# A change to a kernel

A Trainium2 kernel in Tile for eight cores. Each change is traced through the code before it is run; then its result is given, and at the end why.

## The inputs

From the reference program:

~~~python
kernel_name = 'mk_decoder_preln_d1_seqx_r4_8a57bb'
~~~

The reference program's inputs, by name, type and shape, before any split over the cores:

~~~text
x: bfloat16 [8, 100, 512]
ctx_2048: bfloat16 [8, 361, 512]
L0_attn_w_qkv: bfloat16 [1536, 512]
L0_attn_b_qkv: bfloat16 [1536]
L0_attn_w_out: bfloat16 [512, 512]
L0_attn_b_out: bfloat16 [512]
L0_xattn_Wq: bfloat16 [512, 512]
L0_xattn_bq: bfloat16 [512]
L0_xattn_Wk: bfloat16 [512, 512]
L0_xattn_bk: bfloat16 [512]
L0_xattn_Wv: bfloat16 [512, 512]
L0_xattn_bv: bfloat16 [512]
L0_xattn_Wo: bfloat16 [512, 512]
L0_xattn_bo: bfloat16 [512]
L0_ffn_gate_w: bfloat16 [8, 512]
L0_ffn_gate_b: bfloat16 [8]
L0_ffn_W1: bfloat16 [8, 256, 512]
L0_ffn_W2: bfloat16 [8, 512, 256]
L0_ffn_W3: bfloat16 [8, 256, 512]
L0_ffn_Ws1: bfloat16 [256, 512]
L0_ffn_Ws2: bfloat16 [512, 256]
L0_ffn_Ws3: bfloat16 [256, 512]
~~~

## The kernel

This version passes the check below.

~~~python
import math
import concourse.bass as bass
import concourse.tile as tile
from concourse import mybir
from concourse.kernels.custom_comms.operand import DstId, remote_transfer
from concourse.libnrt import (
    TRN2_NUM_CORES_PER_NODE,
    PhysicalAddress,
    get_dma_mask_from_physical,
    logical_to_physical_core_id,
)
BF = mybir.dt.bfloat16
F32 = mybir.dt.float32
ALU = mybir.AluOpType
ACT = mybir.ActivationFunctionType
AX = mybir.AxisListType
ET = mybir.EngineType
T = 100
C = 361
CP = 363
D = 512
E = 8
NEG = -1.0e30
EPS = 1e-5
LIMIT = 1.0e17
SC = 1.0 / math.sqrt(32.0)
KC = [(0, 121), (121, 120), (241, 120)]
BAT = ("core_a", "core_b", "hbm")
def input_shard_spec():
    return {"x": (BAT, None, None), "ctx_2048": (BAT, None, None)}
def gather_to_rank0(tc, everyA, everyB, mine):
    n = TRN2_NUM_CORES_PER_NODE
    def phys(lg, node4):
        return logical_to_physical_core_id(lg, node4, trn_type="TRN2")
    alike = all(phys(lg, 0) == phys(lg, 1) for lg in range(n))
    with tc.collective(replica_groups=[list(range(8))], shared_outs=[everyA[:], everyB[:]], sems=2) as cc:
        for arm in tc.SwitchCoreId([ET.Pool], n=n if alike else 4 * n):
            lg = arm.logical % n
            rank = lg % 8
            ids = [phys(lg - rank + r, arm.node_id_4) for r in range(8)]
            masks = [get_dma_mask_from_physical(p, ids[0]) for p in ids]
            pa = PhysicalAddress.from_phys(ids[0])
            cc.remote_dma_fused(
                [
                    remote_transfer(
                        dst_ids=[DstId(rid=pa.rid, pnc=pa.pnc)],
                        dma_engine_mask=masks[rank],
                        remote_sem=cc.sems[rank // 4].sem,
                        src=mine[:],
                        dst=(everyA, everyB)[rank // 4][:, rank % 4, :],
                    )
                ]
            )
            if rank == 0:
                for h, dst in enumerate((everyA, everyB)):
                    n_eng = sum(bin(m).count("1") for m in masks[4 * h : 4 * h + 4])
                    cc.wait_inc(cc.sems[h], n_eng, acquire=[dst[:]])
def kernel(tc, ins, outs):
    nc = tc.nc
    out = outs[0]
    ins = {k: (v[:] if len(v.shape) == 1 else v[:, :] if len(v.shape) == 2 else v[:, :, :]) for k, v in ins.items()}
    with (
        tc.sbuf_pool(name="w", bufs=1) as wp,
        tc.sbuf_pool(name="sb", bufs=1) as sb,
        tc.sbuf_pool(name="rot", bufs=2) as rot,
        tc.psum_pool(name="ps", bufs=1) as ps,
    ):
        ops = []
        def at(t, fn):
            ops.append((t, len(ops), fn))
        cnt = [0]
        def bk(shape, dt=F32):
            return pst("b", shape, dt, 6)
        def pst(tag, shape, dt=F32, bufs=1):
            cnt[0] += 1
            return ps.tile(shape, dt, name=f"{tag}{cnt[0]}", tag=tag, bufs=bufs)
        def mm(o, l, r, st, sp=False):
            nc.tensor.matmul(o, lhsT=l, rhs=r, start=st, stop=sp, skip_group_check=True)
        def rg(t, g):
            return t[32 * g : 32 * g + 32]
        def wtile(name, rows, cols):
            return wp.tile([128, cols // 128, rows], BF, name=name)
        P = {}
        with tc.manual_schedule(engines={ET.PE, ET.Activation, ET.DVE, ET.Pool, ET.SP}):
            x = sb.tile([T, D], BF, name="x")
            nc.sync.dma_start(out=x[:], in_=ins["x"][0])
            def wT(name, src, rows, cols, eng=nc.sync):
                t = wtile(name, rows, cols)
                eng.dma_start_transpose(out=t[:], in_=src)
                return t
            wk = wT("wk", ins["L0_attn_w_qkv"][512:1024, :], 512, 512)
            nc.scalar.preload_act_table_set("natural_log_exp_and_others")
            wq = wT("wq", ins["L0_attn_w_qkv"][0:512, :], 512, 512)
            ctx = sb.tile([121, 3, D], BF, name="ctx")
            wv = wT("wv", ins["L0_attn_w_qkv"][1024:1536, :], 512, 512)
            wo = wT("wo", ins["L0_attn_w_out"], 512, 512)
            xk = wT("xk", ins["L0_xattn_Wk"], 512, 512)
            xq = wT("xq", ins["L0_xattn_Wq"], 512, 512)
            xv = wT("xv", ins["L0_xattn_Wv"], 512, 512)
            xo = wT("xo", ins["L0_xattn_Wo"], 512, 512)
            ws1 = wT("ws1", ins["L0_ffn_Ws1"], 256, 512)
            ws3 = wT("ws3", ins["L0_ffn_Ws3"], 256, 512)
            ws2 = wT("ws2", ins["L0_ffn_Ws2"], 512, 256)
            w1, w3, w2, w2n = {}, {}, {}, {}
            order = [nc.alloc_registers(f"order{k}", engines=[ET.SP]) for k in range(E)]
            nsp = nc.alloc_registers("n_sp", engines=[ET.SP])
            def slot_load(k):
                e = bass.ds(P["order", k], 1)
                if k >= 3:
                    w2n[k] = wp.tile([128, 4, 256], BF, name=f"w2n_{k}")
                    nc.sync.dma_start(out=w2n[k][:], in_=ins["L0_ffn_W2"][e].rearrange("a (c p) i -> p (a c) i", p=128))
                w1[k] = wT(f"w1_{k}", ins["L0_ffn_W1"][e].rearrange("a i d -> (a i) d"), 256, 512)
                w3[k] = wT(f"w3_{k}", ins["L0_ffn_W3"][e].rearrange("a i d -> (a i) d"), 256, 512)
                if k < 3:
                    w2[k] = wT(f"w2_{k}", ins["L0_ffn_W2"][e].rearrange("a d i -> (a d) i"), 512, 256)
            ident = sb.tile([128, 128], BF, name="ident")
            nc.gpsimd.memset(ident[:], 1.0)
            nc.gpsimd.affine_select(
                out=ident[:], in_=ident[:], compare_op=ALU.is_equal, fill=0.0, base=0,
                pattern=[[-1, 128]], channel_multiplier=1,
            )
            ones = sb.tile([128, 128], BF, name="ones")
            nc.vector.memset(ones[:], 1.0)
            zeros = sb.tile([128, D], BF, name="zeros")
            nc.vector.memset(zeros[:], 0.0)
            B1 = sb.tile([128, D], BF, name="B1")
            nc.vector.memset(B1[:], 0.0)
            B = sb.tile([128, D], BF, name="B")
            nc.vector.memset(B[:], 0.0)
            gb = sb.tile([128, E], BF, name="gb")
            nc.gpsimd.dma_start(out=gb[:], in_=ins["L0_ffn_gate_b"].partition_broadcast(128))
            iop = sb.tile([128, 1], mybir.dt.int32, name="iop")
            nc.gpsimd.iota(iop[:], pattern=[[0, 1]], base=0, channel_multiplier=1)
            nc.gpsimd.dma_start(out=B1[0:3, :], in_=ins["L0_attn_b_qkv"].rearrange("(a n) -> a n", a=3))
            nc.gpsimd.dma_start(out=B1[3:4, :], in_=ins["L0_attn_b_out"].rearrange("(a n) -> a n", a=1))
            mkq = sb.tile([T, T], BF, name="mkq")
            nc.gpsimd.memset(mkq[:], 0.0)
            nc.gpsimd.affine_select(
                out=mkq[:], in_=mkq[:], compare_op=ALU.is_ge, fill=NEG, base=0,
                pattern=[[1, T]], channel_multiplier=-1,
            )
            ctxT = sb.tile([128, 4, CP], BF, name="ctxT")
            hot32 = sb.tile([128, T], BF, name="hot32")
            mine = sb.tile([128, D], BF, name="mine")
            everyA = sb.tile([128, 4, D], BF, name="everyA")
            everyB = sb.tile([128, 4, D], BF, name="everyB")
            gw = sb.tile([8, D], BF, name="gw")
            def ctxload(j):
                o, n = KC[j]
                nc.gpsimd.dma_start(out=ctx[0:n, j, :], in_=ins["ctx_2048"][0, o : o + n, :])
            def bload(row, nm):
                nc.gpsimd.dma_start(out=B[row : row + 1, :], in_=ins[nm].rearrange("(a n) -> a n", a=1))
            bload(5, "L0_xattn_bo")
            nc.gpsimd.memset(hot32[:], 0.0)
            nc.gpsimd.memset(hot32[32:33, :], 1.0)
            ctxload(0)
            bload(32, "L0_xattn_bq")
            nc.gpsimd.memset(mine[:], 0.0)
            ctxload(1)
            nc.gpsimd.memset(ctxT[:, :, 241:242], 0.0)
            nc.gpsimd.memset(ctxT[:, :, 362:363], 0.0)
            ctxload(2)
            nc.gpsimd.dma_start(out=gw[:], in_=ins["L0_ffn_gate_w"])
            bvB = sb.tile([121, D], BF, name="bvB")
            bm4 = sb.tile([128, 4], F32, name="bm4")
            nc.vector.tensor_reduce(
                out=bm4[:], in_=ident[:].rearrange("p (g c) -> p g c", g=4), axis=AX.X, op=ALU.add
            )
            bm = sb.tile([128, 4, T], BF, name="bm")
            nc.vector.tensor_copy(out=bm[:], in_=bm4[:].unsqueeze(2).to_broadcast([128, 4, T]))
            sel8 = sb.tile([128, 8, 128], BF, name="sel8")
            nc.vector.tensor_copy(out=sel8[:], in_=ident[:, 0:8].unsqueeze(2).to_broadcast([128, 8, 128]))
            gtop = sb.tile([128, E], F32, name="gtop")
            gidx = sb.tile([128, E], mybir.dt.uint32, name="gidx")
            gidf = sb.tile([128, E], F32, name="gidf")
            iopf = sb.tile([128, 1], F32, name="iopf")
            gcan = sb.tile([128, E], F32, name="gcan")
            gnf = sb.tile([128, 1], F32, name="gnf")
            gn = sb.tile([128, 1], mybir.dt.int32, name="gn")
            selE = sb.tile([128, E], BF, name="selE")
            def experts_order():
                nc.vector.max(out=gtop[:], in_=gb[:])
                nc.vector.tensor_scalar(
                    out=gcan[:], in0=gtop[:], scalar1=1.01, scalar2=gtop[:, 1:2], op0=ALU.add, op1=ALU.is_ge
                )
                nc.vector.tensor_reduce(out=gnf[:], in_=gcan[:], axis=AX.X, op=ALU.add)
                nc.vector.tensor_copy(out=gn[:], in_=gnf[:])
                nc.vector.max_index(out=gidx[:], in_max=gtop[:], in_values=gb[:])
            at(5.5, experts_order)
            def slot_sel():
                nc.gpsimd.tensor_copy(out=gidf[:], in_=gidx[:])
                nc.gpsimd.tensor_copy(out=iopf[:], in_=iop[:])
                nc.gpsimd.tensor_scalar(out=selE[:], in0=gidf[:], scalar1=iopf[:], scalar2=None, op0=ALU.is_equal)
            at(11.0, slot_sel)
            at(11.1, lambda: (nc.gpsimd.memset(everyA[:], 0.0), nc.gpsimd.memset(everyB[:], 0.0)))
            at(11.2, lambda: nc.gpsimd.dma_start(out=bvB[:], in_=ins["L0_xattn_bv"].partition_broadcast(121)))
            nreg = nc.alloc_registers("n", engines=[ET.PE, ET.Activation, ET.DVE, ET.Pool, ET.SP])
            by_eng = {r.engine: r for r in nreg}
            def n_load(eng):
                nc.reg_load(by_eng[eng], gn[0:1, 0:1])
            at(5.6, lambda: n_load(ET.Activation))
            at(21.99, lambda: n_load(ET.PE))
            at(15.35, lambda: n_load(ET.DVE))
            at(15.2, lambda: n_load(ET.Pool))
            def sp_regs():
                nc.reg_load([next(iter(r)) for r in order], gidx[0:1, 0:8])
                n_load(ET.SP)
                for k in range(E):
                    P["order", k] = nc.snap(order[k], engines=[ET.SP], donate=True, min_val=0, max_val=E - 1)
                slot_load(0)
                slot_load(1)
            at(10.0, sp_regs)
            st = sb.tile([T, 6], F32, name="st")
            mv = sb.tile([T, 2], F32, name="mv")
            l1 = sb.tile([T, 1], F32, name="l1")
            rs1 = sb.tile([T, 1], F32, name="rs1")
            xn = sb.tile([T, D], BF, name="xn")
            xT = sb.tile([128, 4, T], BF, name="xT")
            def f():
                nc.vector.bn_stats(out=st[:], in_=x[:])
                nc.vector.bn_aggr(out=mv[:], in_=st[:])
                nc.scalar.activation(l1[:], mv[:, 1:2], ACT.Ln, bias=EPS)
                nc.scalar.activation(rs1[:], l1[:], ACT.Exp, scale=-0.5)
                nc.vector.tensor_scalar(
                    out=xn[:], in0=x[:], scalar1=mv[:, 0:1], scalar2=rs1[:], op0=ALU.subtract, op1=ALU.mult
                )
                for hf in range(2):
                    pt = bk([128, 2, T], BF)
                    for k in range(2):
                        kk = 2 * hf + k
                        nc.tensor.transpose(pt[:, k, :], xn[:, 128 * kk : 128 * kk + 128], ident[0:T, 0:T])
                    if hf:
                        nc.scalar.copy(xT[:, 2:4], pt[:])
                    else:
                        nc.vector.tensor_copy(out=xT[:, 0:2], in_=pt[:])
            at(2.2, f)
            def warm(n, w=400):
                if "warm" not in P:
                    P["warm"] = pst("y", [128, D])
                for _ in range(n):
                    mm(P["warm"][:, 0:w], zeros[:, 0:128], zeros[:, 0:w], True, True)
            def warmb(n, w=400):
                p = bk([128, D])
                for _ in range(n):
                    mm(p[:, 0:w], zeros[:, 0:128], zeros[:, 0:w], True, True)
            at(21.85, lambda: warmb(2))
            at(21.95, lambda: warmb(1, 100))
            at(22.03, lambda: warmb(7))
            at(0.5, lambda: warm(7))
            at(2.15, lambda: warm(1))
            qz = sb.tile([128, 4, 4, T], BF, name="qz")
            kT = sb.tile([128, 4, T], BF, name="kT")
            pT = sb.tile([T, 4, 4, T], BF, name="pT")
            v = sb.tile([T, D], BF, name="v")
            def kproj():
                pk = bk([128, 4, T])
                for c in range(4):
                    for k in range(4):
                        mm(pk[:, c, :], wk[:, k, 128 * c : 128 * c + 128], xT[:, k, :], k == 0, k == 3)
                nc.scalar.copy(kT[:], pk[:])
            def qproj(c):
                pq = bk([128, T])
                for k in range(4):
                    mm(pq[:], wq[:, k, 128 * c : 128 * c + 128], xT[:, k, :], k == 0)
                mm(pq[:], B1[:, 128 * c : 128 * c + 128], sel8[:, 0, 0:T], False, True)
                masked(qz[:, c], pq, c == 1)
            def masked(dst, p, on_act):
                if on_act:
                    for g in range(4):
                        nc.scalar.activation(dst[:, g, :], p[:], ACT.Copy, scale=bm4[:, g : g + 1])
                else:
                    nc.vector.tensor_tensor(
                        out=dst, in0=p[:].unsqueeze(1).to_broadcast([128, 4, T]), in1=bm[:], op=ALU.mult
                    )
            def sview(c):
                return P["s", c][:]
            def smask(c):
                P["s", c] = bk([T, 4, T])
                mm(sview(c), ident[0:T, 0:T], mkq[:].unsqueeze(1).to_broadcast([T, 4, T]), True)
            def sself(c):
                mm(sview(c), kT[:, c, :], qz[:, c], False, True)
                nc.scalar.activation(pT[:, c], sview(c), ACT.Exp, scale=SC)
            def vproj(hf):
                cs = slice(256 * hf, 256 * hf + 256)
                p = bk([T, 256])
                for i in range(4):
                    mm(p[:], xT[:, i, :], wv[:, i, cs], i == 0)
                mm(p[:], sel8[:, 2, 0:T], B1[:, cs], False, True)
                if hf:
                    nc.vector.tensor_copy(out=v[:, cs], in_=p[:])
                else:
                    nc.scalar.copy(v[:, cs], p[:])
            at(2.0, lambda: smask(0))
            at(2.1, lambda: smask(1))
            at(4.8, kproj)
            at(5.70, lambda: qproj(0))
            at(5.80, lambda: qproj(1))
            at(5.90, lambda: qproj(2))
            at(6.00, lambda: sself(0))
            at(6.10, lambda: qproj(3))
            at(6.15, lambda: smask(2))
            at(6.20, lambda: sself(1))
            at(6.25, lambda: smask(3))
            at(6.40, lambda: sself(2))
            at(6.50, lambda: sself(3))
            at(6.60, lambda: vproj(0))
            at(6.70, lambda: vproj(1))
            def f():
                XT = P["XT"] = pst("xt", [128, 4, T])
                for o in range(4):
                    mm(XT[:, o, :], x[:, 128 * o : 128 * o + 128], ident[0:T, 0:T], o == 0)
            at(4.85, f)
            at(4.86, lambda: [mm(P["XT"][:, o, :], B1[:, 128 * o : 128 * o + 128], sel8[:, 3, 0:T], False) for o in range(4)])
            aT = sb.tile([128, 4, T], BF, name="aT")
            gx = sb.tile([128, 2, 5], F32, name="gx")
            def guard(i):
                nc.vector.tensor_reduce(
                    out=gx[:, 1, i : i + 1], in_=P["rg", i][:].rearrange("p a t -> p (a t)"), axis=AX.X, op=ALU.min
                )
            def recip(p, on_act, i):
                S = P["S", p]
                w = 1 if i > 2 else 2
                r = P["r", p] = P["rg", i] = rot.tile([128, w, T], F32, name=f"r{i}", bufs=1)
                if on_act:
                    lr = rot.tile([128, w, T], F32, name=f"lr{w}")
                    nc.scalar.activation(lr[:], S[:], ACT.Ln)
                    nc.scalar.activation(r[:], lr[:], ACT.Exp, scale=-1.0, accum_out=gx[:, 0, i : i + 1])
                else:
                    nc.vector.reciprocal(r[:], S[:])
            def nmul(p, dst):
                cs = slice(2 * p, 2 * p + 2) if dst is aT or p == 0 else slice(p + 1, p + 2)
                nc.vector.tensor_tensor(
                    out=dst[:, cs, :], in0=P["U", p][:], in1=P["r", p][:], op=ALU.mult
                )
            def sum1(c):
                if c % 2 == 0:
                    P["S", c // 2] = bk([128, 2, T])
                for g in range(4):
                    mm(rg(P["S", c // 2], g)[:, c % 2, :], ones[0:T, 0:32], pT[:, c, g, :], True, True)
            def pv1(c):
                if c % 2 == 0:
                    P["U", c // 2] = bk([128, 2, T])
                for g in range(4):
                    h = 4 * c + g
                    mm(rg(P["U", c // 2], g)[:, c % 2, :], v[:, 32 * h : 32 * h + 32], pT[:, c, g, :], True, True)
            def out1(c):
                for o in range(4):
                    mm(P["XT"][:, o, :], wo[:, c, 128 * o : 128 * o + 128], aT[:, c, :], False, c == 3)
            at(6.65, lambda: (sum1(0), sum1(1)))
            at(6.66, lambda: recip(0, True, 0))
            at(6.76, lambda: (sum1(2), sum1(3)))
            at(6.77, lambda: recip(1, True, 1))
            for c in range(4):
                at(10.0 + 0.1 * c, lambda c=c: pv1(c))
                if c % 2:
                    at(10.01 + 0.1 * c, lambda c=c: nmul(c // 2, aT))
                at(10.7 + 0.1 * c, lambda c=c: out1(c))
            k2 = sb.tile([128, 4, CP], BF, name="k2")
            v2 = sb.tile([121, 3, D], BF, name="v2")
            def ctxtr(j):
                o, n = KC[j]
                p = bk([128, 4, 122], BF)
                for k in range(4):
                    nc.tensor.transpose(p[:, k, 0:n], ctx[0:n, j, 128 * k : 128 * k + 128], ident[0:n, 0:n])
                if j < 3:
                    nc.vector.tensor_copy(out=ctxT[:, :, 121 * j : 121 * j + n], in_=p[:, :, 0:n])
                else:
                    nc.scalar.copy(ctxT[:, :, 121 * j : 121 * j + n], p[:, :, 0:n])
            for j in range(3):
                at((10.15, 10.85, 11.1)[j], lambda j=j: ctxtr(j))
            def k2proj(c):
                p = bk([128, CP])
                for k in range(4):
                    mm(p[:], xk[:, k, 128 * c : 128 * c + 128], ctxT[:, k, :], k == 0, k == 3)
                if c in (1, 2):
                    nc.scalar.copy(k2[:, c, :], p[:])
                else:
                    nc.vector.tensor_copy(out=k2[:, c, :], in_=p[:])
            at(11.75, lambda: k2proj(0))
            at(11.8, lambda: k2proj(1))
            at(11.85, lambda: k2proj(2))
            def v2proj(j, k):
                if k == 0:
                    P["v2", j] = bk([121, D]) if j == 1 else pst("y", [121, D])
                p = P["v2", j]
                mm(p[:], ctxT[:, k, 121 * j : 121 * j + 121], xv[:, k, :], k == 0, k == 3)
                if k == 3:
                    nc.vector.tensor_tensor(out=v2[:, j, :], in0=p[:], in1=bvB[:], op=ALU.add)
            xb = [sb.tile([128, 4, T], BF, name=f"xb{i}") for i in range(2)]
            xcT = [sb.tile([128, 4, T], BF, name=f"xcT{i}") for i in range(2)]
            sq = [sb.tile([128, 4, T], BF, name=f"sq{i}") for i in range(2)]
            ln = [sb.tile([128, T], F32, name=f"ln{i}") for i in range(2)]
            rstd = [sb.tile([128, T], F32, name=f"rstd{i}") for i in range(2)]
            mrep = [sb.tile([128, T], BF, name=f"mrep{i}") for i in range(2)]
            onesd = sb.tile([128, 128], BF, name="onesd")
            at(1.0, lambda: nc.gpsimd.memset(onesd[:], 1.0 / D))
            msq = [sb.tile([128, T], F32, name=f"msq{i}") for i in range(2)]
            var = [sb.tile([128, T], F32, name=f"var{i}") for i in range(2)]
            def lnA(i):
                XT = P["XT"]
                mp = P["mp"] = bk([128, T])
                for hf in range(2):
                    hs = slice(2 * hf, 2 * hf + 2)
                    nc.scalar.copy(xb[i][:, hs], XT[:, hs])
                    nc.vector.tensor_tensor(out=sq[i][:, hs], in0=xb[i][:, hs], in1=xb[i][:, hs], op=ALU.mult)
                    for o in (2 * hf, 2 * hf + 1):
                        mm(mp[:], onesd[:], xb[i][:, o, :], o == 0, o == 3)
                nc.scalar.copy(mrep[i][:], mp[:])
                nc.scalar.activation(msq[i][:], mp[:], ACT.Square)
            def lnB(i):
                ss = bk([128, T])
                for o in range(4):
                    mm(ss[:], onesd[:], sq[i][:, o, :], o == 0, o == 3)
                nc.vector.tensor_tensor(out=var[i][:], in0=ss[:], in1=msq[i][:], op=ALU.subtract)
                nc.vector.tensor_scalar(out=var[i][:], in0=var[i][:], scalar1=0.0, scalar2=None, op0=ALU.max)
                nc.scalar.activation(ln[i][:], var[i][:], ACT.Ln, bias=EPS)
                nc.scalar.activation(rstd[i][:], ln[i][:], ACT.Exp, scale=-0.5)
                nc.vector.tensor_tensor(
                    out=xcT[i][:], in0=xb[i][:], in1=mrep[i][:].unsqueeze(1).to_broadcast([128, 4, T]), op=ALU.subtract
                )
            q2 = sb.tile([128, 4, T], BF, name="q2")
            pT2 = sb.tile([121, 12, 4, T], BF, name="pT2")
            aT2 = sb.tile([128, 4, T], BF, name="aT2")
            at(11.5, lambda: lnA(0))
            def normalized(i, dst):
                lnB(i)
                for hf in range(2):
                    nc.vector.tensor_tensor(
                        out=dst[:, 2 * hf : 2 * hf + 2, :], in0=xcT[i][:, 2 * hf : 2 * hf + 2, :],
                        in1=rstd[i][:].unsqueeze(1).to_broadcast([128, 2, T]), op=ALU.mult,
                    )
            x1T = sb.tile([128, 4, T], BF, name="x1T")
            at(11.7, lambda: normalized(0, x1T))
            def q2proj(c):
                pq = bk([128, T])
                mm(pq[:], B[:, 128 * c : 128 * c + 128], hot32[:], True)
                for k in range(4):
                    mm(pq[:], xq[:, k, 128 * c : 128 * c + 128], x1T[:, k, :], False, k == 3)
                if c == 1:
                    nc.scalar.copy(q2[:, c, :], pq[:])
                else:
                    nc.vector.tensor_copy(out=q2[:, c, :], in_=pq[:])
            def scores(Q, h):
                gs = (2 * h, 2 * h + 1)
                s = [bk([121, 4, T]) for _ in gs]
                for i in range(4):
                    c, j = divmod(4 * Q + i, 3)
                    for g in gs:
                        mm(s[g % 2][:, i, :], rg(k2, g)[:, c, 121 * j : 121 * j + 121], rg(q2, g)[:, c, :], True, True)
                for g in gs:
                    nc.scalar.activation(pT2[:, 4 * Q : 4 * Q + 4, g, :], s[g % 2][:], ACT.Exp, scale=SC)
            def part(c):
                return (0, c) if c < 2 else (c - 1, 0)
            def pv2(c):
                p, q = part(c)
                if c != 1:
                    P["U", p] = bk([128, 2 if c == 0 else 1, T])
                for j, (_, n) in enumerate(KC):
                    for g in range(4):
                        h = 4 * c + g
                        mm(
                            rg(P["U", p], g)[:, q, :], v2[0:n, j, 32 * h : 32 * h + 32],
                            pT2[0:n, 3 * c + j, g, :], j == 0, j == 2,
                        )
            def sum2(c):
                p, q = part(c)
                if c != 1:
                    P["S", p] = bk([128, 2 if c == 0 else 1, T])
                for j, (_, n) in enumerate(KC):
                    for g in range(4):
                        mm(
                            rg(P["S", p], g)[:, q, :], ones[0:n, 0:32], pT2[0:n, 3 * c + j, g, :], j == 0, j == 2
                        )
            def out2(c):
                if c == 0:
                    for o in range(4):
                        mm(P["XT"][:, o, :], B[:, 128 * o : 128 * o + 128], sel8[:, 5, 0:T], False)
                for o in range(4):
                    mm(P["XT"][:, o, :], xo[:, c, 128 * o : 128 * o + 128], aT2[:, c, :], False, c == 3)
            V = [(lambda j=j, k=k: v2proj(j, k)) for j in range(3) for k in range(4)]
            S4 = [(lambda Q=Q, h=h: scores(Q, h)) for Q in range(3) for h in range(2)]
            seq = [
                *[(lambda c=c: q2proj(c)) for c in range(4)],
                S4[0], S4[1], lambda: k2proj(3), S4[2], V[0], V[1], S4[3], *V[2:6], S4[4], V[6], V[7], S4[5], *V[8:12],
                lambda: sum2(0), lambda: sum2(1), lambda: recip(0, True, 2), lambda: pv2(0), lambda: pv2(1),
                lambda: sum2(2), lambda: recip(1, True, 3), lambda: sum2(3), lambda: recip(2, True, 4),
                lambda: pv2(2), lambda: pv2(3),
                lambda: nmul(0, aT2), lambda: nmul(1, aT2), lambda: nmul(2, aT2), *[(lambda c=c: out2(c)) for c in range(4)],
            ]
            for i, fn in enumerate(seq):
                at(15.0 + 0.01 * i, fn)
            def yinit():
                for hf, tag in enumerate(("y", "xt")):
                    y = P["y", hf] = pst(tag, [T, 256])
                    for o in range(2):
                        mm(y[:, 128 * o : 128 * o + 128], xb[1][:, 2 * hf + o, :], ident[:], o == 0)
            at(22.01, yinit)
            x2T = sb.tile([128, 4, T], BF, name="x2T")
            at(21.9, lambda: lnA(1))
            at(22.0, lambda: normalized(1, x2T))
            gwT = sb.tile([128, 4, 8], BF, name="gwT")
            def f():
                pg = bk([128, 4, 8])
                for k in range(4):
                    mm(pg[:, k, :], gw[0:8, 128 * k : 128 * k + 128], selE[0:8, :], True, True)
                nc.scalar.copy(gwT[:], pg[:])
            at(11.55, f)
            gm = sb.tile([T, 1], F32, name="gm")
            ge = sb.tile([T, E], F32, name="ge")
            gs = sb.tile([T, 1], F32, name="gs")
            gr = sb.tile([T, 1], F32, name="gr")
            sc = sb.tile([T, E], F32, name="sc")
            bi = sb.tile([T, E], F32, name="bi")
            top = sb.tile([T, 8], F32, name="top")
            DWP = ((0, 2), (2, 2), (4, 4))
            dwR = {e0: sb.tile([T, ne, 128], BF, name=f"dwR{e0}") for e0, ne in DWP}
            dwB = sb.tile([128, E, T], BF, name="dwB")
            gok = sb.tile([128, 2, 5], BF, name="gok")
            gcnt = sb.tile([1, 1], mybir.dt.int32, name="gcnt")
            def gate(guards=False):
                pl = bk([128, 512])
                for k in range(4):
                    mm(pl[0:T, 0:E], x2T[:, k, :], gwT[:, k, :], k == 0, k == 3)
                nc.vector.tensor_reduce(out=gm[:], in_=pl[0:T, 0:E], axis=AX.X, op=ALU.max, negate=True)
                if guards:
                    guard(3)
                    guard(4)
                    nc.vector.tensor_scalar(out=gok[:, 0, :], in0=gx[:, 0], scalar1=LIMIT, scalar2=None, op0=ALU.is_lt)
                    nc.vector.tensor_scalar(
                        out=gok[:, 1, :], in0=gx[:, 1], scalar1=1.0 / LIMIT, scalar2=None, op0=ALU.is_gt
                    )
                nc.scalar.activation(ge[:], pl[0:T, 0:E], ACT.Exp, bias=gm[:], accum_out=gs[:])
                nc.scalar.preload_act_table_set("silu_and_others")
                nc.vector.reciprocal(gr[:], gs[:])
                nc.vector.scalar_tensor_tensor(
                    out=bi[:], in0=ge[:], scalar=gr[:], in1=gtop[0:T], op0=ALU.mult, op1=ALU.add
                )
                nc.vector.max(out=top[:], in_=bi[:])
                nc.vector.scalar_tensor_tensor(
                    out=sc[:], in0=bi[:], scalar=top[:, 1:2], in1=ge[:], op0=ALU.is_ge, op1=ALU.mult
                )
                for e0, ne in DWP:
                    (nc.gpsimd if e0 else nc.vector).tensor_scalar(
                        out=dwR[e0][:], in0=sc[:, e0 : e0 + ne].unsqueeze(2).to_broadcast([T, ne, 128]),
                        scalar1=gr[:], scalar2=1.0, op0=ALU.mult, op1=ALU.mult,
                    )
            at(23.0, lambda: gate(True))
            def guard_end():
                pc = bk([128, 512])
                for m in range(10):
                    mm(pc[0:1, 0:1], gok[:, m // 5, m % 5 : m % 5 + 1], ones[:, 0:1], m == 0, m == 9)
                nc.vector.tensor_copy(out=gcnt[:], in_=pc[0:1, 0:1])
            for i, t in enumerate((15.095, 15.145, 15.295)):
                at(t, lambda i=i: guard(i))
            at(23.62, guard_end)
            greg = nc.alloc_registers("guard", engines=[ET.PE, ET.Activation, ET.DVE, ET.Pool, ET.SP])
            g_eng = {r.engine: r for r in greg}
            def g_load(eng):
                nc.reg_load(g_eng[eng], gcnt[0:1, 0:1])
            at(24.95, lambda: g_load(ET.PE))
            at(24.95, lambda: g_load(ET.Activation))
            at(24.95, lambda: g_load(ET.DVE))
            at(24.95, lambda: g_load(ET.Pool))
            def gate2(e0, ne):
                pb = bk([128, ne, T])
                for e in range(ne):
                    mm(pb[:, e, :], dwR[e0][:, e, :], ident[0:T, 0:T], True, True)
                if e0:
                    nc.scalar.copy(dwB[:, e0 : e0 + ne, :], pb[:])
                else:
                    nc.vector.tensor_copy(out=dwB[:, e0 : e0 + ne, :], in_=pb[:])
            def wts(i):
                if i == 0:
                    return ws1, ws3, 0, ws2, 0
                return w1[i - 1], w3[i - 1], 0, w2[i - 1], 0
            def w2turn(k):
                w2[k] = wtile(f"w2_{k}", 512, 256)
                for q in range(2):
                    p = bk([128, 512], BF)
                    for c in range(4):
                        nc.tensor.transpose(p[:, 128 * c : 128 * c + 128], w2n[k][:, c, 128 * q : 128 * q + 128], ident[:])
                    if q:
                        nc.vector.tensor_copy(out=w2[k][:, q, :], in_=p[:])
                    else:
                        nc.scalar.copy(w2[k][:, q, :], p[:])
            def up(i):
                a1, a3, c0, _, _ = wts(i)
                hp = P["hp", i] = bk([128, 4, T])
                for q in range(4):
                    w = a1 if q < 2 else a3
                    for k in range(4):
                        mm(hp[:, q, :], w[:, k, c0 + 128 * (q % 2) : c0 + 128 * (q % 2) + 128], x2T[:, k, :], k == 0, k == 3)
            def silu(i):
                if ("sl", i) not in P:
                    sl = P["sl", i] = rot.tile([128, 2, T], BF, name="sl", bufs=9)
                    nc.scalar.activation(sl[:], P["hp", i][:, 0:2, :], ACT.Silu)
            def actf(i):
                hp = P["hp", i]
                silu(i)
                sl = P.pop(("sl", i))
                hT = P["hT", i] = rot.tile([128, 2, T], BF, name="hT", bufs=9)
                if i == 0:
                    nc.vector.tensor_tensor(out=hT[:], in0=sl[:], in1=hp[:, 2:4, :], op=ALU.mult)
                else:
                    t2 = rot.tile([128, 2, T], BF, name="t2", bufs=9)
                    nc.vector.tensor_tensor(
                        out=t2[:], in0=hp[:, 2:4, :], in1=dwB[:, i - 1, :].unsqueeze(1).to_broadcast([128, 2, T]),
                        op=ALU.mult,
                    )
                    nc.vector.tensor_tensor(out=hT[:], in0=sl[:], in1=t2[:], op=ALU.mult)
            def down(i):
                _, _, _, a2, d0 = wts(i)
                for hf in range(2):
                    for q in range(2):
                        mm(P["y", hf][:], P["hT", i][:, q, :], a2[:, q, d0 + 256 * hf : d0 + 256 * hf + 256], False)
            at(23.5, lambda: up(0))
            at(23.6, lambda: up(1))
            at(23.65, lambda: gate2(*DWP[0]))
            at(24.75, lambda: gate2(*DWP[1]))
            at(24.92, lambda: gate2(*DWP[2]))
            at(23.7, lambda: actf(0))
            at(23.71, lambda: silu(1))
            at(24.6, lambda: actf(1))
            at(24.7, lambda: up(2))
            at(24.8, lambda: down(0))
            at(24.9, lambda: actf(2))
            for _, _, fn in sorted(ops, key=lambda z: z[:2]):
                fn()
        n = nc.snap(nreg, donate=True, min_val=2, max_val=E)
        ENG = {ET.PE, ET.Activation, ET.DVE, ET.Pool, ET.SP}
        def more(k):
            if k == E:
                with tc.manual_schedule(engines=ENG):
                    down(k - 1)
                    down(k)
                return
            with tc.If(n > k, preferred_fallthrough_block=False) as cmp:
                with tc.manual_schedule(engines=ENG):
                    slot_load(k)
                    if k >= 3:
                        w2turn(k)
                    up(k + 1)
                    actf(k + 1)
                    down(k - 1)
                more(k + 1)
            with cmp.Else():
                with tc.manual_schedule(engines=ENG):
                    down(k - 1)
                    down(k)
        more(2)
        with tc.manual_schedule(engines=ENG):
            nc.vector.tensor_copy(out=mine[0:T, 0:256], in_=P["y", 0][:])
            nc.scalar.copy(mine[0:T, 256:512], P["y", 1][:])
            g_load(ET.SP)
            n_ok = nc.snap(greg, donate=True, min_val=0, max_val=1280)
        def exact():
            def layernorm_T(src, nme, dst):
                st = sb.tile([T, 6], F32, name=f"fst{nme}")
                mv = sb.tile([T, 2], F32, name=f"fmv{nme}")
                ln = sb.tile([T, 1], F32, name=f"fln{nme}")
                rs = sb.tile([T, 1], F32, name=f"frs{nme}")
                xn = sb.tile([T, D], BF, name=f"fxn{nme}")
                nc.vector.bn_stats(out=st[:], in_=src)
                nc.vector.bn_aggr(out=mv[:], in_=st[:])
                nc.scalar.activation(ln[:], mv[:, 1:2], ACT.Ln, bias=EPS)
                nc.scalar.activation(rs[:], ln[:], ACT.Exp, scale=-0.5)
                nc.vector.tensor_scalar(
                    out=xn[:], in0=src, scalar1=mv[:, 0:1], scalar2=rs[:], op0=ALU.subtract, op1=ALU.mult
                )
                p = bk([128, 4, T], BF)
                for k in range(4):
                    nc.tensor.transpose(p[:, k, :], xn[:, 128 * k : 128 * k + 128], ident[0:T, 0:T])
                nc.vector.tensor_copy(out=dst[:], in_=p[:])
            def projT(dst, w, src, bias=None, hot=None):
                p = bk([128, 4, T])
                for c in range(4):
                    for k in range(4):
                        mm(p[:, c, :], w[:, k, 128 * c : 128 * c + 128], src[:, k, :], k == 0, k == 3 and bias is None)
                    if bias is not None:
                        mm(p[:, c, :], bias[:, 128 * c : 128 * c + 128], hot, False, True)
                nc.vector.tensor_copy(out=dst[:], in_=p[:])
            def proj(w, src, hot, bias):
                p = bk([T, D])
                for k in range(4):
                    mm(p[:], src[:, k, :], w[:, k, :], k == 0)
                mm(p[:], hot, bias[:], False, True)
                return p
            def normalize(U, S, nme):
                r = sb.tile([128, 4, T], F32, name=f"fr{nme}")
                nc.vector.reciprocal(r[:], S[:])
                a = sb.tile([128, 4, T], BF, name=f"fa{nme}")
                nc.vector.tensor_tensor(out=a[:], in0=U[:], in1=r[:], op=ALU.mult)
                return a
            nc.scalar.preload_act_table_set("natural_log_exp_and_others")
            mqk = sb.tile([T, T], BF, name="fmqk")
            nc.gpsimd.memset(mqk[:], 0.0)
            nc.gpsimd.affine_select(
                out=mqk[:], in_=mqk[:], compare_op=ALU.is_ge, fill=NEG, base=0,
                pattern=[[-1, T]], channel_multiplier=1,
            )
            ind4 = sb.tile([128, 4], F32, name="find4")
            nc.vector.tensor_reduce(
                out=ind4[:], in_=ident[:].rearrange("p (g c) -> p c g", g=4)[:, 0:4, :], axis=AX.X, op=ALU.add
            )
            sel = sb.tile([128, 4, 128], BF, name="fsel")
            nc.vector.tensor_copy(out=sel[:], in_=ind4[:].unsqueeze(2).to_broadcast([128, 4, 128]))
            hot32 = sb.tile([128, T], BF, name="fhot")
            nc.gpsimd.memset(hot32[:], 0.0)
            nc.gpsimd.memset(hot32[32:33, :], 1.0)
            nm = sb.tile([T, 128], BF, name="fnm")
            nc.vector.memset(nm[:], 0.0)
            nm2 = sb.tile([T, 128], BF, name="fnm2")
            nc.vector.memset(nm2[:], 0.0)
            xT = sb.tile([128, 4, T], BF, name="fxT")
            layernorm_T(x[:], "1", xT)
            qT = sb.tile([128, 4, T], BF, name="fqT")
            kT = sb.tile([128, 4, T], BF, name="fkT")
            projT(qT, wq, xT, B1, sel8[:, 0, 0:T])
            projT(kT, wk, xT, B1, sel8[:, 1, 0:T])
            pv = proj(wv, xT, sel8[:, 2, 0:T], B1)
            v = sb.tile([T, D], BF, name="fv")
            nc.scalar.copy(v[:], pv[:])
            for g in range(4):
                s1 = bk([T, 4, T])
                mm(s1[:], ident[0:T, 0:T], mqk[:].unsqueeze(1).to_broadcast([T, 4, T]), True)
                for c in range(4):
                    mm(s1[:, c, :], rg(qT, g)[:, c, :], rg(kT, g)[:, c, :], False, True)
                nc.vector.tensor_reduce(
                    out=nm[:, 32 * g : 32 * g + 4], in_=s1[:], axis=AX.X, op=ALU.max, negate=True
                )
            pn = bk([128, T], BF)
            nc.tensor.transpose(pn[:], nm[:], ident[0:T, 0:T])
            nmT = sb.tile([128, T], BF, name="fnmT")
            nc.vector.tensor_copy(out=nmT[:], in_=pn[:])
            U = pst("xt", [128, 4, T])
            S = pst("y", [128, 4, T])
            for g in range(4):
                s2 = bk([T, 4, T])
                mm(s2[:], ident[0:T, 0:T], mkq[:].unsqueeze(1).to_broadcast([T, 4, T]), True)
                for c in range(4):
                    mm(s2[:, c, :], rg(kT, g)[:, c, :], rg(qT, g)[:, c, :], False)
                    mm(s2[:, c, :], rg(sel, g)[:, c, 0:T], rg(nmT, g), False, True)
                pg = rot.tile([T, 4, T], BF, name="fpT")
                nc.scalar.activation(pg[:], s2[:], ACT.Exp, scale=SC)
                for c in range(4):
                    h = 4 * c + g
                    mm(rg(U, g)[:, c, :], v[:, 32 * h : 32 * h + 32], pg[:, c, :], True, True)
                    mm(rg(S, g)[:, c, :], ones[0:T, 0:32], pg[:, c, :], True, True)
            po = proj(wo, normalize(U, S, "1"), sel8[:, 3, 0:T], B1)
            x1 = sb.tile([T, D], F32, name="fx1")
            nc.vector.tensor_tensor(out=x1[:], in0=po[:], in1=x[:], op=ALU.add)
            x1T = sb.tile([128, 4, T], BF, name="fx1T")
            layernorm_T(x1[:], "2", x1T)
            q2 = sb.tile([128, 4, T], BF, name="fq2")
            nc.vector.tensor_copy(out=k2[:, :, 241:242], in_=k2[:, :, 240:241])
            projT(q2, xq, x1T, B, hot32[:])
            U2 = pst("xt", [128, 4, T])
            S2 = pst("y", [128, 4, T])
            for c in range(4):
                for g in range(4):
                    s = bk([T, C + 1])
                    mm(s[:], rg(q2, g)[:, c, :], rg(k2, g)[:, c, 0 : C + 1], True, True)
                    nc.vector.tensor_reduce(
                        out=nm2[:, 32 * g + c : 32 * g + c + 1], in_=s[:], axis=AX.X, op=ALU.max, negate=True
                    )
                pn = bk([128, T], BF)
                nc.tensor.transpose(pn[:], nm2[:], ident[0:T, 0:T])
                nT = rot.tile([128, T], BF, name="fnT")
                nc.vector.tensor_copy(out=nT[:], in_=pn[:])
                for g in range(4):
                    h = 4 * c + g
                    for j, (o, n) in enumerate(KC):
                        s = bk([121, T])
                        mm(s[0:n], rg(k2, g)[:, c, 121 * j : 121 * j + n], rg(q2, g)[:, c, :], True)
                        mm(s[0:n], rg(sel, g)[:, c, 0:n], rg(nT, g), False, True)
                        pg = rot.tile([121, T], BF, name="fpT2", bufs=4)
                        nc.scalar.activation(pg[0:n], s[0:n], ACT.Exp, scale=SC)
                        mm(rg(U2, g)[:, c, :], v2[0:n, j, 32 * h : 32 * h + 32], pg[0:n], j == 0, j == 2)
                        mm(rg(S2, g)[:, c, :], ones[0:n, 0:32], pg[0:n], j == 0, j == 2)
            po = proj(xo, normalize(U2, S2, "2"), sel8[:, 5, 0:T], B)
            x2 = sb.tile([T, D], F32, name="fx2")
            nc.vector.tensor_tensor(out=x2[:], in0=po[:], in1=x1[:], op=ALU.add)
            layernorm_T(x2[:], "3", x2T)
            gate()
            for e0, ne in DWP:
                gate2(e0, ne)
            for hf, tag in enumerate(("y", "xt")):
                P["y", hf] = pst(tag, [T, 256])
                mm(P["y", hf][:], zeros[:, 0:T], zeros[:, 0:256], True)
            for i in range(9):
                if i > 2:
                    slot_load(i - 1)
                if i > 3:
                    w2turn(i - 1)
                up(i)
                actf(i)
                down(i)
            for hf in range(2):
                cs = slice(256 * hf, 256 * hf + 256)
                nc.vector.tensor_tensor(out=mine[0:T, cs], in0=P["y", hf][:], in1=x2[:, cs], op=ALU.add)
        with tc.If(n_ok != 1280, preferred_fallthrough_block=False):
            exact()
        nc.scalar.dma_start(out=out[0], in_=mine[0:T, :])
        gather_to_rank0(tc, everyA, everyB, mine)
        nc.sync.dma_start(out=out[1:4].rearrange("b s d -> s b d"), in_=everyA[0:T, 1:4, :])
        nc.scalar.dma_start(out=out[4:8].rearrange("b s d -> s b d"), in_=everyB[0:T, :, :])
~~~

## The check

Each version is built for the chip and then run in the instruction-level simulator with its race detector on. The run must end, and the outputs must be finite and agree with the reference within bounds. A version can fail by a data race, a semaphore race, a deadlock, NaN or inf, wrong values, a read of memory that it has not written, or a refusal by the build. The simulator fills memory that was never written with NaN and refuses most reads of bytes that still belong to an earlier tile. Tile gives a tile its slot at its first write; tiles of one tag take their slots in the order in which the code first writes them, while other ready work may be reordered; a deadlock over slots is found when the kernel is built.

## Change 1, to the kernel above

~~~diff
--- before.py
+++ after.py
@@ -191,7 +191,7 @@
                 nc.gpsimd.tensor_copy(out=gidf[:], in_=gidx[:])
                 nc.gpsimd.tensor_copy(out=iopf[:], in_=iop[:])
                 nc.gpsimd.tensor_scalar(out=selE[:], in0=gidf[:], scalar1=iopf[:], scalar2=None, op0=ALU.is_equal)
-            at(11.0, slot_sel)
+            at(5.65, slot_sel)
             at(11.1, lambda: (nc.gpsimd.memset(everyA[:], 0.0), nc.gpsimd.memset(everyB[:], 0.0)))
             at(11.2, lambda: nc.gpsimd.dma_start(out=bvB[:], in_=ins["L0_xattn_bv"].partition_broadcast(121)))
             nreg = nc.alloc_registers("n", engines=[ET.PE, ET.Activation, ET.DVE, ET.Pool, ET.SP])
@@ -367,18 +367,24 @@
                 else:
                     nc.scalar.copy(ctxT[:, :, 121 * j : 121 * j + n], p[:, :, 0:n])
             for j in range(3):
-                at((10.15, 10.85, 11.1)[j], lambda j=j: ctxtr(j))
-            def k2proj(c):
-                p = bk([128, CP])
-                for k in range(4):
+                at((5.95, 6.605, 6.761)[j], lambda j=j: ctxtr(j))
+            def k2proj(c, ks=range(4)):
+                if 0 in ks:
+                    P["k2", c] = bk([128, CP])
+                p = P["k2", c]
+                for k in ks:
                     mm(p[:], xk[:, k, 128 * c : 128 * c + 128], ctxT[:, k, :], k == 0, k == 3)
-                if c in (1, 2):
-                    nc.scalar.copy(k2[:, c, :], p[:])
-                else:
-                    nc.vector.tensor_copy(out=k2[:, c, :], in_=p[:])
-            at(11.75, lambda: k2proj(0))
+                if 3 in ks:
+                    if c < 3:
+                        nc.scalar.copy(k2[:, c, :], p[:])
+                    else:
+                        nc.vector.tensor_copy(out=k2[:, c, :], in_=p[:])
+            at(11.4, lambda: k2proj(0, (0, 1)))
+            at(11.65, lambda: k2proj(0, (3,)))
+            at(11.7, lambda: normalized(0, x1T))
             at(11.8, lambda: k2proj(1))
             at(11.85, lambda: k2proj(2))
+            at(11.86, lambda: k2proj(3, (0, 1)))
             def v2proj(j, k):
                 if k == 0:
                     P["v2", j] = bk([121, D]) if j == 1 else pst("y", [121, D])
@@ -389,7 +395,8 @@
             xb = [sb.tile([128, 4, T], BF, name=f"xb{i}") for i in range(2)]
             xcT = [sb.tile([128, 4, T], BF, name=f"xcT{i}") for i in range(2)]
             sq = [sb.tile([128, 4, T], BF, name=f"sq{i}") for i in range(2)]
-            ln = [sb.tile([128, T], F32, name=f"ln{i}") for i in range(2)]
+            mhalf = sb.tile([128, T], F32, name="mhalf")
+            at(1.0, lambda: nc.gpsimd.memset(mhalf[:], -0.5))
             rstd = [sb.tile([128, T], F32, name=f"rstd{i}") for i in range(2)]
             mrep = [sb.tile([128, T], BF, name=f"mrep{i}") for i in range(2)]
             onesd = sb.tile([128, 128], BF, name="onesd")
@@ -403,6 +410,8 @@
                     hs = slice(2 * hf, 2 * hf + 2)
                     nc.scalar.copy(xb[i][:, hs], XT[:, hs])
                     nc.vector.tensor_tensor(out=sq[i][:, hs], in0=xb[i][:, hs], in1=xb[i][:, hs], op=ALU.mult)
+                    if hf and i == 0:
+                        k2proj(0, (2,))
                     for o in (2 * hf, 2 * hf + 1):
                         mm(mp[:], onesd[:], xb[i][:, o, :], o == 0, o == 3)
                 nc.scalar.copy(mrep[i][:], mp[:])
@@ -411,10 +420,11 @@
                 ss = bk([128, T])
                 for o in range(4):
                     mm(ss[:], onesd[:], sq[i][:, o, :], o == 0, o == 3)
-                nc.vector.tensor_tensor(out=var[i][:], in0=ss[:], in1=msq[i][:], op=ALU.subtract)
-                nc.vector.tensor_scalar(out=var[i][:], in0=var[i][:], scalar1=0.0, scalar2=None, op0=ALU.max)
-                nc.scalar.activation(ln[i][:], var[i][:], ACT.Ln, bias=EPS)
-                nc.scalar.activation(rstd[i][:], ln[i][:], ACT.Exp, scale=-0.5)
+                nc.vector.scalar_tensor_tensor(
+                    out=var[i][:], in0=ss[:], scalar=EPS, in1=msq[i][:], op0=ALU.add, op1=ALU.subtract
+                )
+                nc.vector.tensor_scalar(out=var[i][:], in0=var[i][:], scalar1=EPS, scalar2=None, op0=ALU.max)
+                nc.gpsimd.tensor_tensor(out=rstd[i][:], in0=var[i][:], in1=mhalf[:], op=ALU.pow)
                 nc.vector.tensor_tensor(
                     out=xcT[i][:], in0=xb[i][:], in1=mrep[i][:].unsqueeze(1).to_broadcast([128, 4, T]), op=ALU.subtract
                 )
@@ -430,16 +440,16 @@
                         in1=rstd[i][:].unsqueeze(1).to_broadcast([128, 2, T]), op=ALU.mult,
                     )
             x1T = sb.tile([128, 4, T], BF, name="x1T")
-            at(11.7, lambda: normalized(0, x1T))
             def q2proj(c):
                 pq = bk([128, T])
-                mm(pq[:], B[:, 128 * c : 128 * c + 128], hot32[:], True)
                 for k in range(4):
-                    mm(pq[:], xq[:, k, 128 * c : 128 * c + 128], x1T[:, k, :], False, k == 3)
-                if c == 1:
-                    nc.scalar.copy(q2[:, c, :], pq[:])
+                    mm(pq[:], xq[:, k, 128 * c : 128 * c + 128], x1T[:, k, :], k == 0, k == 3)
+                if c % 2:
+                    nc.scalar.activation(q2[:, c, :], pq[:], ACT.Identity, bias=bqT[:, c : c + 1])
                 else:
-                    nc.vector.tensor_copy(out=q2[:, c, :], in_=pq[:])
+                    nc.vector.tensor_scalar(
+                        out=q2[:, c, :], in0=pq[:], scalar1=bqT[:, c : c + 1], scalar2=None, op0=ALU.add
+                    )
             def scores(Q, h):
                 gs = (2 * h, 2 * h + 1)
                 s = [bk([121, 4, T]) for _ in gs]
@@ -481,8 +491,9 @@
             S4 = [(lambda Q=Q, h=h: scores(Q, h)) for Q in range(3) for h in range(2)]
             seq = [
                 *[(lambda c=c: q2proj(c)) for c in range(4)],
-                S4[0], S4[1], lambda: k2proj(3), S4[2], V[0], V[1], S4[3], *V[2:6], S4[4], V[6], V[7], S4[5], *V[8:12],
-                lambda: sum2(0), lambda: sum2(1), lambda: recip(0, True, 2), lambda: pv2(0), lambda: pv2(1),
+                S4[0], S4[1], lambda: k2proj(3, (2, 3)), S4[2], V[0], V[1], S4[3], V[2], V[3], S4[4], *V[4:6],
+                lambda: sum2(0), lambda: sum2(1), S4[5], *V[6:12],
+                lambda: recip(0, True, 2), lambda: pv2(0), lambda: pv2(1),
                 lambda: sum2(2), lambda: recip(1, True, 3), lambda: sum2(3), lambda: recip(2, True, 4),
                 lambda: pv2(2), lambda: pv2(3),
                 lambda: nmul(0, aT2), lambda: nmul(1, aT2), lambda: nmul(2, aT2), *[(lambda c=c: out2(c)) for c in range(4)],
@@ -499,12 +510,15 @@
             at(21.9, lambda: lnA(1))
             at(22.0, lambda: normalized(1, x2T))
             gwT = sb.tile([128, 4, 8], BF, name="gwT")
+            bqT = sb.tile([128, 4], F32, name="bqT")
             def f():
-                pg = bk([128, 4, 8])
+                pg = bk([128, 4, 9])
                 for k in range(4):
-                    mm(pg[:, k, :], gw[0:8, 128 * k : 128 * k + 128], selE[0:8, :], True, True)
-                nc.scalar.copy(gwT[:], pg[:])
-            at(11.55, f)
+                    mm(pg[:, k, 0:8], gw[0:8, 128 * k : 128 * k + 128], selE[0:8, :], True, True)
+                    mm(pg[:, k, 8:9], B[:, 128 * k : 128 * k + 128], hot32[:, 0:1], True, True)
+                nc.scalar.copy(gwT[:], pg[:, :, 0:8])
+                nc.scalar.copy(bqT[:], pg[:, :, 8])
+            at(10.02, f)
             gm = sb.tile([T, 1], F32, name="gm")
             ge = sb.tile([T, E], F32, name="ge")
             gs = sb.tile([T, 1], F32, name="gs")
~~~

### Trace

1. The hunks, in diff order.
- `slot_sel` moves from 11.0 to 5.65 (Pool; `gidf`, `iopf`, `selE`).
- `ctxtr(0..2)` move to 5.95, 6.605 and 6.761 (PE, DVE, tag `b`, `ctxT`). `k2proj` takes a subset `ks` and keeps its PSUM tile in `P["k2", c]`. Chunk 0 is split over 11.4, inside `lnA(0)`, and 11.65; chunk 3 over 11.86 and the sequence at 15. ACT evacuates c<3.
- The `ln` tiles go; `mhalf` [128,100] F32 comes, filled by Pool at 1.0.
- `lnA` with i == 0 issues `k2proj(0, (2,))` in its second half.
- `lnB` uses one fused DVE operation, a max with EPS, and a Pool `pow`.
- `q2proj` drops its bias matmul and adds `bqT` on evacuation.
- `seq` moves `sum2(0)`, `sum2(1)` and some `V` entries.
- The gate helper `f` makes `pg` [128,4,9], also fills `bqT`, and moves from 11.55 to 10.02.

2. Does the earlier `slot_sel` read something unwritten? It reads `gidx` and `iop`. `gidx` comes from `nc.vector.max_index` in `experts_order` at 5.5, emitted before 5.65; `iop` comes from an unscheduled Pool `iota` earlier still. The Pool queue now waits at 5.65 for DVE. DVE at 5.5 needs `gb`, whose DMA Pool issued before. Earlier DVE work (LayerNorm 1, needing `x`, ACT, PE) needs only constants that Pool produced earlier, such as `ident`. There is no cycle.

3. Does the earlier `ctxtr` change the data? It reads `ctx[0:n, j, ...]`, filled by `ctxload(j)` in the setup code, so the writer precedes the reader in the trace. Destinations: j=0 writes columns 0..120, j=1 121..240, j=2 242..361. Columns 241 and 362 come from the two Pool memsets in setup. All 363 columns have a writer before 11.4. With n=121 the bf16 transpose has an odd count; the Trainium skill's PSUM page says such a write zeroes the half-word after the last element. The tile is 122 wide, so the zero lands in column 121 of the same row, which is not copied, and 244 bytes per row keeps rows word-aligned.

4. Can tag `b` (6 banks) deadlock? Count the tiles still needed later in program order.
- At 5.95: s0, s1 and the `ctxtr` tile, 3.
- Through 6.25: at most s2, s3 and one more.
- At 6.605: the `vproj(0)` tile was already read by its ACT copy, and s2, s3 by `sself`. At 6.761: S1 and the transpose tile, 2.
- At 10.02: U0, held from `pv1(0)` until `nmul` at 10.11, and `pg`, whose two ACT copies follow at once: 2.
- At 11.4: K0. Inside `lnA(0)`: K0 and `mp`. K0's last matmul and copy are at 11.65, before `ss`.
- At 11.86: K3 stays held. The four `q2proj` tiles are each evacuated in their own call. `S4[0]`, `S4[1]` add two tiles each, read by the Exp inside `scores`: at most 3. K3 closes before `S4[2]`.
- `V[4]` opens the j=1 tile; `sum2(0)` opens S0; `S4[5]` adds two: 4. `V[7]` frees the j=1 tile.
The count stays below 6, and each consumer that frees a slot precedes the later writers on its own queue. Closed by counts.

5. Does splitting an accumulation group spoil it? For c=0, k=0 carries start, then k=1, k=2 inside `lnA`, k=3 at 11.65. Between them `mp` matmuls with `o == 0` start their own group. The PSUM page of the Trainium skill says `first_mm` clears only the bank holding its output. K0 ([128,363] F32, 1452 bytes) and `mp` are different live tiles, hence in different banks. The `mp` group keeps its order: o=0,1, the K0 matmul, o=2,3. For c=3, k=0,1 run at 11.86 and k=2,3 in `seq`, with only other tiles between. `P["k2", 0]` is set at 11.4 before its uses.
`lnA(1)` skips the inserted call through `i == 0`.

6. Do scores, sums and values still come in order? `scores(Q, h)` uses chunks 4Q..4Q+3, c = chunk // 3. Q=0 needs k2 c=0,1; Q=1 c=1,2; Q=2 (chunks 8..11) c=2,3. `k2proj(3, (2, 3))` stands before `S4[2]`, so before Q=2. `sum2(0)` reads chunks 0..2 and `sum2(1)` 3..5, for all g. Those come from `S4[0]`..`S4[3]`, all earlier.
`pv2(0)` needs all of v2; `V[6:12]` ends before it. j=2 takes the `y` bank after the DVE add of `V[3]`, which waits for its matmuls and for `bvB`, whose DMA Pool issued at 11.2.
The list keeps its length: `recip(0, True, 2)` is still at index 25, so the guard at 15.295 finds `P["rg", 2]`.

7. Is the new `lnB` right and legal? `(ss + EPS) - msq`, then max with EPS, equals max(var, 0) + EPS. The first operation has one PSUM tensor input (`ss`) and one SBUF (`msq`), within the limit of one PSUM input. Pool then computes `var ** -0.5` from `var[i]` and `mhalf`, both SBUF F32 and [128,100], output SBUF; nothing on Pool touches PSUM. `mhalf` is written by Pool at 1.0 and Tile orders it. The base is at least 1e-5, so the power is finite. Would the builder refuse `ALU.pow` on Pool? The Trainium skill does not say whether that two-tensor form exists; no printed line refuses it. A residual risk. Does Pool reach it? Before 11.7 it has, after `slot_sel` (step 2), the `everyA/B` memsets and the `bvB` DMA, neither waiting on LayerNorm. For i=1, Pool has `n_load` at 15.2 before it, which waits only for `gn`.
The `ln` list has no other reader: the `ln` in `layernorm_T` is local.

8. Is `bqT` correct? `pg[:, k, 8:9]` is B.T @ `hot32[:, 0:1]`; `hot32` is 1 only in row 32, and row 32 of B is `L0_xattn_bq`, so element p of column k is bq[128k+p]. B was zeroed whole, so no NaN enters. `pg` row stride is 9 F32, total 144 bytes; each of its matmuls both starts and stops, so the clearing of bits loses no data. All nine columns of each k are written before the two copies.
`q2proj` then takes start at k==0 and adds `bqT[:, c : c + 1]`, F32 per partition, by ACT Identity for odd c and DVE add for even c. Does Identity survive the loaded table set? The ScalarE page lists identity among the cheap functions that every set holds. `bqT` is written at 10.02, read from 15.0.

9. Are the names bound when the lambdas run? `normalized`, `x1T` and `bqT` are assigned before the sorted loop calls the functions. Each `at(..., f)` passes the current function object. `exact` still projects with B and its own `hot32`, and reads `k2`, `v2`, `gwT` under unchanged names.

10. Space: two F32 tiles of 400 bytes leave; 400 bytes and 16 bytes arrive. SBUF use shrinks.

11. Weighing: no fault was found. The riskiest new access is the K3 bank held open from 11.86 across `q2proj` and two `scores` calls; `S4[0], S4[1], lambda: k2proj(3, (2, 3))` closes it with at most three tiles live. What remains is the acceptance of `pow` on Pool. The forecast is that the version passes.

Verdict before the run: it passes the check (chance of passing: 88 in 100).

### Result

The version passed the check.

## Why change 1 passed

A near version read memory that it had not written, or went out of bounds:

~~~text
concourse.bass_interp.WorkerFailure: Worker process crashed during simulation: 1 (exit code 1), 2 (exit code 1), 3 (exit code 1), 4 (exit code 1), 5 (exit code 1), 6 (exit code 1), 7 (exit code 1), 8 (exit code 1)
Worker 1 raised RuntimeError: Attempt to read data for sbuf tensor selE_187 (id: 44) accessed memory that's uninitialized
(The other workers' errors are in this exception's `raised`, and on stderr.)
~~~

From that version to this one:

~~~diff
--- before.py
+++ after.py
@@ -192,5 +192,5 @@
                 nc.gpsimd.tensor_copy(out=iopf[:], in_=iop[:])
                 nc.gpsimd.tensor_scalar(out=selE[:], in0=gidf[:], scalar1=iopf[:], scalar2=None, op0=ALU.is_equal)
-            at(11.0, slot_sel)
+            at(5.65, slot_sel)
             at(11.1, lambda: (nc.gpsimd.memset(everyA[:], 0.0), nc.gpsimd.memset(everyB[:], 0.0)))
             at(11.2, lambda: nc.gpsimd.dma_start(out=bvB[:], in_=ins["L0_xattn_bv"].partition_broadcast(121)))
~~~

The weakest place is the moved gate helper `f`. At 10.02 it now runs `mm(pg[:, k, 0:8], gw[0:8, 128 * k : 128 * k + 128], selE[0:8, :], True, True)`, whereas before the change it ran at 11.55, behind `slot_sel` at 11.0. The callbacks are executed in the order of `sorted(ops, key=lambda z: z[:2])`, so that number decides whether the write of `selE` is traced before the read.

The line that keeps it right is `at(5.65, slot_sel)`: it follows `experts_order` at 5.5, which writes `gidx`, and precedes 10.02.

The near version differs only in having `at(11.0, slot_sel)`. There the matmul at 10.02 is traced before any writer of `selE`, so no read-after-write dependency exists to wait on, and all eight workers crash; Worker 1's message names the uninitialized `selE_187`. The rule is that Tile orders a read only behind writes already traced. The order of tracing comes from the code's sort, and the message shows the consequence.

The other new inputs also have earlier writers: `bqT` at 10.02 before `q2proj` at 15.0, `mhalf` at 1.0 before `lnB` at 11.7, and `ctxT` complete by 6.761 before 11.4.

On a chip. No chip run of this version is shown, and a pass in the simulator leaves that open.

The trace in hindsight. The forecast was right. Steps 2 and 8 hold the needed times, 5.65 and 10.02, but neither checks `selE` as the operand of the moved helper; step 2 tests only what `slot_sel` reads and whether its wait closes a cycle, so the move was not recognized as the deciding line. Step 11 calls the K3 bank "the riskiest new access", while the near version broke on `selE`.

Step 4 is true at 6.605: s2 and s3 were read by `sself` by then, and S0 from `sum1` opens only at 6.65. It is also true in "S1 and the transpose tile, 2": at 6.761 the S0 tile, allocated at 6.65, was read by `recip` at 6.66, and S1 opens at 6.76, so 2 holds.

The run settles the doubt in step 7: `pow` on Pool is accepted by builder and simulator.

To carry over. When a scheduled consumer is moved earlier in a Tile kernel, compare its new time with the time of the writer of each operand, because a reader traced before its writer gets no dependency on that write.
